# A change to a kernel

A Trainium2 kernel in raw Bass. Each change is traced through the code before it is run; then its result is given, and at the end why.

## The inputs

From the reference program:

~~~python
kernel_name = 'mk_perceiver_d1_seqx_r8_b7f3fa'
~~~

The reference program's inputs, by name, type and shape:

~~~text
x: float32 [16, 64, 128]
ctx_1024: float32 [16, 1601, 128]
L0_xattn_Wq: float32 [128, 128]
L0_xattn_bq: float32 [128]
L0_xattn_Wk: float32 [128, 128]
L0_xattn_bk: float32 [128]
L0_xattn_Wv: float32 [128, 128]
L0_xattn_bv: float32 [128]
L0_xattn_Wo: float32 [128, 128]
L0_xattn_bo: float32 [128]
L0_attn_ln1_w: float32 [128]
L0_attn_ln1_b: float32 [128]
L0_attn_ln2_w: float32 [128]
L0_attn_ln2_b: float32 [128]
L0_attn_in_proj_w: float32 [644, 128]
L0_attn_conv_w: float32 [384, 4]
L0_attn_conv_b: float32 [384]
L0_attn_dt_bias: float32 [4]
L0_attn_A_log: float32 [4]
L0_attn_D_param: float32 [4]
L0_attn_norm_w: float32 [256]
L0_attn_out_proj_w: float32 [128, 256]
L0_attn_fc_w: float32 [512, 128]
L0_attn_fc_b: float32 [512]
L0_attn_proj_w: float32 [128, 512]
L0_attn_proj_b: float32 [128]
L0_ffn_centroid: float32 [8, 128]
L0_ffn_Wg: float32 [8, 128, 342]
L0_ffn_bg: float32 [8, 342]
L0_ffn_W1: float32 [8, 128, 342]
L0_ffn_b1: float32 [8, 342]
L0_ffn_W2: float32 [8, 342, 128]
L0_ffn_b2: float32 [8, 128]
~~~

## The kernel

This version passes the check below. Parts that the changes do not touch are left out, as marked.

~~~python
from contextlib import ExitStack
import concourse.bass as bass
from concourse import mybir
ALU = mybir.AluOpType
ACT = mybir.ActivationFunctionType
AX = mybir.AxisListType
F32 = mybir.dt.float32
BF16 = mybir.dt.bfloat16
P = 128
B, LQ, LK = 16, 64, 1601
H, HD = 16, 8
T = B * LQ
NT = T // P
EPS = 1e-5
G = 4
GH = H // G
PAIR = 2 * HD
TERM = 3 * PAIR
HALVES = (0, 64)
NK = (LK + P - 1) // P
CH = 401
LKP = NK * P
LKS = 1632
VW, VH = GH * HD + 2, GH - 1
# ... lines 25 to 34 stand in the diff
V_BK, V_BQ, V_LN1W, V_LN1B, V_LN2W, V_LN2B = 0, 1, 5, 6, 7, 8
V_CW, V_CB, V_D, V_NW, V_FCB = 9, 21, 24, 26, 28
V_BQL = 32
NV = 36
R_BV, R_BO, R_PB, R_ALOG, R_DTB = 0, 128, 256, 384, 388
NR = 392
MH = 4
E, NH, HT = 8, 3, 114
DT_LAST = 15
def keys_of(k):
    return min(P, LK - k * P)
def units_at(i, k):
    found = []
    for b in (i + 1, i + 2):
        lead = {1: 0, 2: 3}.get(b)
        found += [(b, u) for u in range(16) if 1 <= b < B and NK * i + k == (
            NK * (b - 2) + UNIT_STEPS[u] if lead is None else NK * (b - 1) - lead + (lead + 8) * u // 16)]
    return found
def sums_at(i, k):
    return [(b, s) for b in (i - 1, i) if b >= 0 for s in range(NK) if NK * (b - i) + SUM_STEPS[s] == k]
def keys_at(i, k):
# ... lines 56 to 62 stand in the diff
    found += [("s", p, at - 5 * p) for p in range(3) if at in (5 * p, 5 * p + 1)]
    return found + [("o", p, 0) for p in range(3) if at == 5 * p + 4]
TOKENS = (0, P, 512, T)
SPARE_FIRST = [("v", 0, j) for j in range(4)] + [("k", 1, c) for c in range(4)] + [("x", 1, 0), ("x", 2, 0)]
SPARE_FIRST += [("q", 1, 0), ("q", 1, 1)]
SPARE_LATER = [("q", 1, 2), ("q", 1, 3)] + [("v", 1, 0), ("v", 1, 1), ("q", 2, 0), ("q", 2, 1), ("v", 1, 2),
               ("v", 1, 3), ("q", 2, 2), ("q", 2, 3)] + [("k", 2, c) for c in range(4)]
SPARE = {what: n for n, what in enumerate(SPARE_FIRST + SPARE_LATER)}
QUERIES_OF = {2: ("q", 1, G - 1), 8: ("q", 2, G - 1)}
LATE_Q = [what for what in SPARE_FIRST + SPARE_LATER if what[0] == "q"]
def ring_order():
    order = [("k", 0, 0), ("k", 0, 1), ("x", 0, 0), ("q", 0, 0)]
    order += [("m", 0, u) for u in range(16)] + [("t", 0, 0), ("v", 2, 0), ("v", 2, 1)]
    for i in range(B):
        for k in range(NK):
            order += [("k",) + half for half in keys_at(i, k) if half[1] == 0]
            order += [("m",) + unit for unit in units_at(i, k)[:1]]
            if k == V_STEP and 0 < i < B - 2:
                order += [("v", i + 2, half) for half in range(2)]
            order += [("k",) + half for half in keys_at(i, k) if half[1] == 1]
            order += [("m",) + unit for unit in units_at(i, k)[1:]]
            if k == turn_step(i) and i + 1 < B:
                order += [("t", i + 1, 0)]
            order += [what for what in tail_at(i, k) if what[0] != "w" and what[2] == 0]
    return order
# ... lines 88 to 94 stand in the diff
EMPTIED = {what: emptied(what) for what in ring_order()}
HOLDERS = ring_order()
def spend(pe, out, lhs, rhs, times):
    for _ in range(times):
        pe.matmul(out, lhs, rhs, start=True, stop=True)
def attention(nc, A, keep):
    with ExitStack() as ctx:
        def sb(name, shape, dt=F32):
            return ctx.enter_context(nc.sbuf_tensor(name, shape, dt))
        def pb(name, shape, dt=F32):
            return ctx.enter_context(nc.psum_tensor(name, shape, dt))
        def sem(name):
            return ctx.enter_context(nc.semaphore(name))
        wq = sb("wq", [P, G, P])
        wkv = sb("wkv", [P, 2, P])
        wkv_hi = sb("wkv_hi", [P, 2, P], BF16)
        wkv_lo = sb("wkv_lo", [P, 2, P], BF16)
        one = sb("one", [P, 1])
        nident = sb("nident", [P, P])
        bq_exp = sb("bq_exp", [P, G])
        stats = sb("stats", [P, NT, 6])
        mean_var = sb("mean_var", [P, NT, 2])
        rstd = sb("rstd", [P, NT])
        shift_x = sb("shift_x", [P, NT])
        xn = sb("xn", [P, NT, P])
        xnT = sb("xnT", [P, T])
        root_of_one = sb("root_of_one", [P, 1])
        q_terms = sb("q_terms", [P, G, T], BF16)
        ctx_in = sb("ctx_in", [P, 2, LK])
        ctx_hi = sb("ctx_hi", [P, 2, LKP], BF16)
        ctx_lo = sb("ctx_lo", [P, 2, LKP], BF16)
        k_full = sb("k_full", [P, 4 * CH])
        k_hi = sb("k_hi", [P, LKS], BF16)
        k_lo = sb("k_lo", [P, LKS], BF16)
        k_stack = sb("k_stack", [P, NSLOT, G, LKS], BF16)
        q_cur = sb("q_cur", [P, NQ, G, 2, LQ], BF16)
        values = sb("values", [P, NSLOT, NK, G * VW])
        probs = sb("probs", [P, NPROB, H * LQ])
        half_max = sb("half_max", [P, 2, 2, G, 4])
        row_max = sb("row_max", [P, 16])
        ones_in = sb("ones_in", [2 * NSLOT * G, LKS], BF16)
        shift_hi = sb("shift_hi", [16, P], BF16)
        shift = sb("shift", [16, P], BF16)
        o_tok, oT = xn[:, 0:4, :], xn[:, 4:8, :]
        sel_in = xnT[0:3 * MH, 0:MH * P]
        o_rden = sb("o_rden", [P, 2, H])
        wide = pb("wide", [P, 2, 1024])
        score = pb("score", [P, NSCORE, 512])
        sums = pb("sums", [P, 512])
        q_full = keep.sums
        s_x = sem("s_x")
        s_const = sem("s_const")
        s_wkv = sem("s_wkv")
        s_later = sem("s_later")
        s_ctx = [sem(f"s_ctx{i}") for i in range(2)]
        s_ones = sem("s_ones")
        s_one = sem("s_one")
        s_wsplit = sem("s_wsplit")
        s_init = sem("s_init")
        s_stat = sem("s_stat")
        s_sqrt = sem("s_sqrt")
        s_xn = sem("s_xn")
        s_norm = sem("s_norm")
        s_head = sem("s_head")
        s_low0 = sem("s_low0")
        s_klo0 = sem("s_klo0")
        s_ident = sem("s_ident")
        s_wq = sem("s_wq")
        s_nident = sem("s_nident")
        s_qhigh0 = sem("s_qhigh0")
        s_qlow = sem("s_qlow")
        s_spare = sem("s_spare")
        s_spare_out = sem("s_spare_out")
        s_first = sem("s_first")
        s_splithi = sem("s_splithi")
        s_split = sem("s_split")
        s_wide = sem("s_wide")
        s_by_act = sem("s_by_act")
        s_by_dve = sem("s_by_dve")
        s_khi0 = sem("s_khi0")
        s_khi = sem("s_khi")
        s_klo = sem("s_klo")
        s_stack = [[sem(f"s_stack{i}_{pair}") for pair in range(2)] for i in range(NSLOT)]
# ... lines 178 to 184 left out
        s_pv = sem("s_pv")
# ... lines 186 to 197 left out
        def is_empty(e, what):
            act_did, count = EMPTIED[what]
            e.wait_ge(s_by_act if act_did else s_by_dve, count)
# ... lines 201 to 205 left out
        def filled(e, what):
            e.wait_ge(s_wide, RING[what] + 1)
            return RING[what] % 2
# ... lines 209 to 215 left out
        def stack_lies(e, b, pair):
            e.wait_ge(s_stack[b % NSLOT][pair], N_STACK * (b // NSLOT + 1))
        @block.sync
        def _(sp):
# ... lines 220 to 232 left out
            def at_step(i, k):
                if i >= 1:
                    sp.wait_ge(s_score, 2 * (NK * i + k))
# ... lines 236 to 257 left out
            def stack(i, b):
                n = b % NSLOT
                if b >= NSLOT:
                    sp.wait_ge(s_score, 2 * NK * (b - NSLOT + 1))
# ... lines 262 to 277 left out
            def load_experts(i, k, m, r):
                if m < 2:
                    sp.wait_ge(s_split, B - 1)
# ... lines 281 to 287 left out
            for i in range(-2, B):
                if i == -2:
                    first_stack()
                elif i + 2 < B:
# ... lines 292 to 298 left out
                if 4 <= i + 5 < B:
                    load(i, i + 5, (0, 1))
                if i == B - 4:
                    sp.dma_start(sel_in, A["sel"].rearrange("k h c -> k (h c)")).then_inc(s_selin, 16)
                if i == B - 4:
# ... lines 304 to 306 left out
                if i == B - 3:
# ... lines 308 to 310 left out
                if 1 <= i + 1 < B:
                    put_shift(i + 1)
                if 4 <= i + 5 < B:
                    load(i, i + 5, (2, 3))
                if i == B - 4:
                    for r in range(1, 4):
                        load_experts(i, 9 + r, 1, r)
                if i == B - 3:
# ... lines 319 to 322 left out
        def _(pool):
# ... lines 324 to 359 left out
            def lay_queries(b):
                if b >= NQ:
                    pool.wait_ge(s_score, 2 * NK * (b - NQ + 1))
# ... lines 363 to 381 left out
            for what in LATE_Q[0:G]:
# ... lines 383 to 386 left out
            for what in LATE_Q[G:]:
                low_queries(what)
            for i in range(B):
                if i + 4 < B:
                    split(i + 4)
                if i + PREFETCH < B:
# ... lines 393 to 422 left out
        def _(pe):
# ... lines 424 to 437 left out
            def first_queries():
                w = half_free(pe, ("q", 0, 0))
                is_empty(pe, ("x", 0, 0))
                for g in range(G):
                    last = pe.matmul(wide[:, w, P * g:P * g + P], wq[:, g, :], xnT[:, 0:P], start=True, stop=True)
                last.then_inc(s_wide, 1)
            def make_spare(what):
                kind, b, j = what
                out = fill_spare(what)
                if kind == "v":
                    for k in range(4 * j, min(4 * j + 4, NK)):
# ... lines 449 to 452 left out
                elif kind == "k":
# ... lines 454 to 458 left out
                elif kind == "x":
# ... lines 460 to 466 left out
            def keys(b, half):
# ... lines 468 to 472 left out
                for c in range(2):
                    at = CH * (2 * half + c)
                    last = product3(wide[:, w, 512 * c:512 * c + CH], wkv_hi[:, 0, :], wkv_lo[:, 0, :],
                                    ctx_hi[:, n, at:at + CH], ctx_lo[:, n, at:at + CH])
                last.then_inc(s_wide, 1)
            def vals(b, half):
                n, w = b % 2, half_free(pe, ("v", b, half))
                for k in range(7 * half, 7 + 6 * half):
                    at = P * (k - 7 * half)
                    ks = slice(k * P, k * P + P)
                    last = product3(wide[:, w, at:at + P], ctx_hi[:, n, ks], ctx_lo[:, n, ks],
                                    wkv_hi[:, 1, :], wkv_lo[:, 1, :])
                last.then_inc(s_wide, 1)
            def maxima(b, u):
                g, part = u // 4, u % 4
                n, w = b % NSLOT, half_free(pe, ("m", b, u))
# ... lines 489 to 493 left out
                for p, half in enumerate(HALVES):
                    last = pe.matmul(wide[:, w, 512 * p:512 * p + CH],
# ... lines 496 to 498 left out
            def turn_max(b):
                w = half_free(pe, ("t", b, 0))
                pe.wait_ge(s_rowmax, 2 * (b + 1))
                pe.matmul(wide[0:16, w, 0:P], row_max[:, :], nident[:], start=True, stop=True).then_inc(s_wide, 1)
            def turn_sums(p, t):
# ... lines 504 to 507 left out
                for j in range(GH):
                    at = P * (GH * t + j)
                    last = pe.transpose(wide[:, w, at:at + P],
# ... lines 511 to 513 left out
            def turn_tokens(p):
                w = half_free(pe, ("o", p, 0))
                pe.wait_ge(s_otok, p + 1)
                for t in range(2):
                    last = pe.transpose(wide[:, w, P * t:P * t + P], o_tok[:, 2 * (p % 2) + t, :], keep.ident[:])
                last.then_inc(s_wide, 1)
            def project_tokens(p):
# ... lines 521 to 524 left out
                for t in range(2):
                    last = pe.matmul(wide[:, w, 512 + P * t:512 + P * t + P], oT[:, 2 * (p % 2) + t, :], keep.wo[:],
                                     start=True, stop=True)
                last.then_inc(s_att, 1)
            def scores(b, k):
                n, m, step = b % NSLOT, keys_of(k), NK * b + k
# ... lines 531 to 534 left out
                if step == 0:
                    pe.wait_ge(s_spare_out, len(SPARE))
                if 2 * step + 1 >= NSCORE:
                    pe.wait_ge(s_exp, 2 * step + 1 - NSCORE + 1)
                for g in range(G):
                    for p, half in enumerate(HALVES):
                        last = pe.matmul(score[0:m, (2 * step + p) % NSCORE, P * g:P * g + P],
                                         k_stack[half:half + TERM + 2, n, g, k * P:k * P + m],
                                         q_cur[half:half + TERM + 2, b % NQ, g].rearrange("p h q -> p (h q)"),
                                         start=True, stop=True)
                        if g == G - 1:
                            last.then_inc(s_score, 1)
            def sum_values(b, k):
                n, m, slot = b % NSLOT, keys_of(k), (NK * b + k) % NPROB
                if k == 0:
                    if b < 2:
                        spare_emptied(pe, ("v", b, 3))
                    else:
                        is_empty(pe, ("v", b, 1))
                    if b:
                        pe.wait_ge(s_sums, b)
                pe.wait_ge(s_exp, 2 * (NK * b + k) + 2)
                for c, (first, heads) in enumerate(((0, VH), (VH, 1))):
                    for g in range(G):
                        q = (GH * g + first) * LQ
                        last = pe.matmul(sums[32 * g:32 * g + 32, first * LQ:(first + heads) * LQ],
                                         values[0:m, n, k, VW * g + 2 * c:VW * g + 2 * c + 32],
                                         probs[0:m, slot, q:q + heads * LQ],
                                         start=(k == 0 and c == 0), stop=(k == NK - 1), skip_group_check=True)
                last.then_inc(s_pv, 1)
            pe.wait_ge(s_wsplit, 2)
            pe.wait_ge(s_init, 3)
            keys(0, 0)
            keys(0, 1)
            pe.wait_ge(s_ident, 16)
            w = half_free(pe, ("x", 0, 0))
            turned_tokens(wide[:, w, :], 0).then_inc(s_wide, 1)
            pe.wait_ge(s_wq, 16)
            first_queries()
            for what in SPARE_FIRST:
                make_spare(what)
            for u in range(16):
                maxima(0, u)
                if u < 10:
                    make_spare(SPARE_LATER[u])
                elif u >= 12:
                    make_spare(SPARE_LATER[u - 2])
            pe.wait_ge(s_nident, 16)
            turn_max(0)
            for half in range(2):
                vals(2, half)
            for i in range(B):
                for k in range(NK):
                    scores(i, k)
                    units = units_at(i, k)
                    for b, half in keys_at(i, k):
                        if half == 0:
                            keys(b, half)
                    if k in SUMS_BEFORE_MAXIMA:
                        for b, s in sums_at(i, k):
                            sum_values(b, s)
                    if units:
                        maxima(*units[0])
                    if k == V_STEP and 0 < i < B - 2:
                        for half in range(2):
                            vals(i + 2, half)
                    for b, half in keys_at(i, k):
                        if half == 1:
                            keys(b, half)
                    if k not in SUMS_BEFORE_MAXIMA:
                        for b, s in sums_at(i, k):
                            sum_values(b, s)
                    for unit in units[1:]:
                        maxima(*unit)
                    if k == turn_step(i) and i + 1 < B:
                        turn_max(i + 1)
                    for kind, p, t in tail_at(i, k):
                        if kind == "s":
                            turn_sums(p, t)
                        elif kind == "o":
# ... lines 615 to 620 stand in the diff
            spend(pe, wide[:, RING["s", 2, 0] % 2, 0:512], ctx_hi[:, 0, 0:P], ctx_hi[:, 0, P:P + 512], 9)
        @block.scalar
        def _(act):
            for to, of in ((keep.vecs, A["vecs"]), (keep.marks, A["marks"])):
                act.dma_start(to[:], of).then_inc(s_const, 16)
            act.dma_start(keep.ident[:], A["ident"]).then_inc(s_ident, 16)
            act.dma_start(wq[:], A["wq"]).then_inc(s_wq, 16)
            act.dma_start(nident[:], A["nident"]).then_inc(s_nident, 16)
            act.wait_ge(s_one, 1)
            nc.scalar.activation(root_of_one[:], one[:], ACT.Sqrt)
            for half, there in enumerate((s_head, s_ctx[0])):
                ks = slice(2 * CH * half, min(2 * CH * half + 2 * CH, LK))
                act.wait_ge(there, 16)
                nc.scalar.copy(ctx_hi[:, 0, ks], ctx_in[:, 0, ks]).then_inc(s_first, 1)
            def first_keys(half):
                w = filled(act, ("k", 0, half))
                nc.scalar.activation(k_hi[:, 2 * CH * half:2 * CH * half + 2 * CH].rearrange("p (c k) -> p c k", c=2),
                                     wide[:, w, :].rearrange("p (c k) -> p c k", c=2)[:, :, 0:CH], ACT.Identity,
                                     bias=keep.vecs[:, V_BK:V_BK + 1]).then_inc(s_khi0, 1)
            def normalise(t):
                nc.scalar.activation(xn[:, t, :], keep.x[:, t, :], ACT.Identity, bias=shift_x[:, t:t + 1],
                                     scale=rstd[:, t:t + 1]).then_inc(s_xn, 1)
            def first_high():
                w = filled(act, ("q", 0, 0))
                for g in range(G):
                    last = nc.scalar.activation(q_terms[:, g, 0:P], wide[:, w, P * g:P * g + P], ACT.Identity,
                                                bias=keep.vecs[:, V_BQL + g:V_BQL + g + 1],
                                                scale=keep.marks[:, M_LOW:M_LOW + 1])
                last.then_inc(s_qhigh0, 1)
            def empty_spare(what):
                kind, b, j = what
                spare_made(act, what)
                src = spare_bank(what)
                if kind == "v":
                    nk = min(4, NK - 4 * j)
                    to = values[:, b % NSLOT, 4 * j:4 * j + nk, :].rearrange("p k (g c) -> p k g c", g=G)
                    for k in range(nk):
                        last = nc.scalar.copy(to[:, k, :, 1:VW - 1],
                                              src[:, P * k:P * k + P].rearrange("p (g c) -> p g c", g=G))
                elif kind == "k":
                    if j == 0 and b > 1:
                        act.wait_ge(s_klo, b - 1)
                    last = nc.scalar.activation(k_full[:, CH * j:CH * j + CH], src[:, 0:CH], ACT.Identity,
                                                bias=keep.vecs[:, V_BK:V_BK + 1])
                else:
                    toks = slice(TOKENS[b], TOKENS[b + 1])
                    got = src[:, 0:toks.stop - toks.start]
                    if kind == "x":
                        last = nc.scalar.copy(xnT[:, toks], got)
                    else:
                        nc.scalar.activation(q_terms[:, j, toks], got, ACT.Identity,
                                             bias=keep.vecs[:, V_BQL + j:V_BQL + j + 1],
                                             scale=keep.marks[:, M_LOW:M_LOW + 1]).then_inc(s_qhigh0, 1)
                        act.wait_ge(s_qhigh0, 2 + LATE_Q.index(what))
                        last = nc.scalar.activation(q_full[:, j, toks], got, ACT.Identity,
                                                    bias=keep.vecs[:, V_BQ + j:V_BQ + j + 1])
                last.then_inc(s_spare_out, 1)
            act.wait_ge(s_const, 16 * 2)
            act.wait_ge(s_init, 5)
            first_keys(0)
            first_keys(1)
            act.wait_ge(s_stat, 2 * NT + 2)
            nc.scalar.activation(rstd[:], rstd[:], ACT.Sqrt).then_inc(s_sqrt, 1)
            act.wait_ge(s_norm, 1)
            normalise(0)
            w = filled(act, ("x", 0, 0))
            nc.scalar.copy(xnT[:, 0:P], wide[:, w, 0:P]).then_inc(s_by_act, 1)
            for t in range(1, 4):
                normalise(t)
            first_high()
            for t in range(4, NT):
                normalise(t)
            for what in SPARE_FIRST:
                empty_spare(what)
            nc.scalar.activation(bq_exp[:], keep.vecs[:, V_BQL:V_BQL + G], ACT.Exp)
            for what in SPARE_LATER:
                empty_spare(what)
            act.wait_ge(s_qcur, 2)
            act.wait_ge(s_shift, 1)
            for p, half in enumerate(HALVES):
                act.dma_start(q_cur[half + TERM:half + TERM + 2, 0].rearrange("p g h q -> p (g h q)"),
                              shift[8 * p:8 * p + 8, :]).then_inc(s_shin, 16)
            def keys_out(b, half):
                w = filled(act, ("k", b, half))
                src = wide[:, w, :].rearrange("p (c k) -> p c k", c=2)[:, :, 0:CH]
                if half == 0 and b > 1:
                    act.wait_ge(s_klo, b - 1)
# ... lines 708 to 713 stand in the diff
                    act.wait_ge(s_qlow, len(LATE_Q))
                nc.scalar.copy(keep.sums[:, :, b * LQ:b * LQ + LQ],
                               sums[:, 0:GH * LQ].rearrange("p (j q) -> p j q", j=GH)).then_inc(s_sums, 1)
            for i in range(B):
                for k in range(NK):
                    m, step = keys_of(k), NK * i + k
                    for p in range(2):
                        act.wait_ge(s_score, 2 * step + p + 1)
                        if p == 0 and step >= NPROB:
                            act.wait_ge(s_pv, step - NPROB + 1)
                        nc.scalar.activation(
# ... lines 725 to 732 stand in the diff
            sums_out(B - 1)
            nc.scalar.activation(root_of_one[:], one[:], ACT.Sqrt)
        @block.vector
        def _(dve):
            dve.memset(values[:].rearrange("p n k (g c) -> p (n k g) c", c=VW)[:, :, 0:VW:VW - 1],
                       1.0).then_inc(s_init, 1)
            for buf in (ctx_hi, ctx_lo):
                dve.memset(buf[:, :, LK:LKP], 0.0).then_inc(s_init, 1)
            for buf in (k_hi, k_lo):
                dve.memset(buf[:, LK:LKS], 0.0).then_inc(s_init, 1)
            dve.memset(ones_in[:], 1.0).then_inc(s_init, 1)
            for half, there in enumerate((s_head, s_ctx[0])):
                ks = slice(2 * CH * half, min(2 * CH * half + 2 * CH, LK))
                dve.wait_ge(there, 16)
                dve.wait_ge(s_first, half + 1)
                dve.tensor_tensor(ctx_lo[:, 0, ks], ctx_in[:, 0, ks], ctx_hi[:, 0, ks],
                                  ALU.subtract).then_inc(s_low0, 1)
            def first_low_keys(half):
                w = filled(dve, ("k", 0, half))
                dve.wait_ge(s_khi0, half + 1)
                ks = slice(2 * CH * half, 2 * CH * half + 2 * CH)
                dve.scalar_tensor_tensor(
                    out=k_lo[:, ks].rearrange("p (c k) -> p c k", c=2),
                    in0=wide[:, w, :].rearrange("p (c k) -> p c k", c=2)[:, :, 0:CH],
                    scalar=keep.vecs[:, V_BK:V_BK + 1], in1=k_hi[:, ks].rearrange("p (c k) -> p c k", c=2),
                    op0=ALU.add, op1=ALU.subtract).then_inc(s_klo0, 1)
                dve.wait_ge(s_klo0, half + 1)
                dve.sem_inc(s_by_dve, 1)
            dve.wait_ge(s_x, 16)
            for t in range(NT):
                dve.bn_stats(stats[:, t, :], keep.x[:, t, :]).then_inc(s_stat, 1)
            dve.wait_ge(s_const, 16 * 2)
            dve.wait_ge(s_init, 6)
            first_low_keys(0)
            for t in range(NT):
                dve.wait_ge(s_stat, t + 1)
                dve.bn_aggr(mean_var[:, t, :], stats[:, t, :]).then_inc(s_stat, 1)
            dve.wait_ge(s_stat, 2 * NT)
            dve.tensor_scalar(rstd[:], mean_var[:, :, 1], EPS, None, ALU.add).then_inc(s_stat, 1)
            dve.wait_ge(s_stat, 2 * NT + 1)
            dve.reciprocal(rstd[:], rstd[:]).then_inc(s_stat, 1)
            dve.wait_ge(s_sqrt, 1)
            dve.scalar_tensor_tensor(out=shift_x[:], in0=mean_var[:, :, 0], scalar=-1.0, in1=rstd[:],
                                     op0=ALU.mult, op1=ALU.mult).then_inc(s_norm, 1)
            first_low_keys(1)
            w = filled(dve, ("q", 0, 0))
            dve.wait_ge(s_qhigh0, 1)
            for g in range(G):
                last = dve.scalar_tensor_tensor(
                    out=q_terms[:, g, 0:P], in0=wide[:, w, P * g:P * g + P],
                    scalar=keep.vecs[:, V_BQ + g:V_BQ + g + 1], in1=q_terms[:, g, 0:P],
                    op0=ALU.add, op1=ALU.subtract)
# ... lines 785 to 792 stand in the diff
            def maximum(b, u):
                w = filled(dve, ("m", b, u))
                dve.tensor_reduce(half_max[:, b % 2, :, u // 4, u % 4],
                                  wide[:, w, :].rearrange("p (c k) -> p c k", c=2)[:, :, 0:CH],
                                  AX.X, ALU.max).then_inc(s_by_dve, 1)
            def row_maxima(b):
                dve.wait_ge(s_by_dve, EMPTIED["m", b, 15][1])
                if b:
                    dve.wait_ge(s_wide, RING["t", b - 1, 0] + 1)
                for p in range(2):
                    dve.tensor_reduce(row_max[:, 8 * p:8 * p + 8].rearrange("p (a g) -> p a g", a=2),
                                      half_max[:, b % 2, p].unsqueeze(1).to_broadcast([P, 2, G, 4]),
                                      AX.X, ALU.max).then_inc(s_rowmax, 1)
            def shifts(b):
                w = filled(dve, ("t", b, 0))
                if b:
                    dve.wait_ge(s_shin, 32 * b)
                dve.tensor_copy(shift_hi[:, :], wide[0:16, w, 0:P]).then_inc(s_neg, 1)
                dve.wait_ge(s_neg, b + 1)
                dve.scalar_tensor_tensor(out=shift[:, :], in0=shift_hi[:, :],
                                         scalar=keep.marks[0:16, M_SIGN:M_SIGN + 1], in1=wide[0:16, w, 0:P],
                                         op0=ALU.mult, op1=ALU.add).then_inc(s_shift, 1)
                dve.wait_ge(s_shift, b + 1)
                dve.sem_inc(s_by_dve, 1)
            small = [0]
            def count(ins):
                small[0] += 1
                ins.then_inc(s_small, 1)
            def settle():
                dve.wait_ge(s_small, small[0])
            def divide(p):
                w, both = filled(dve, ("s", p, 0)), slice(2 * (p % 2), 2 * (p % 2) + 2)
                r = o_rden[:].rearrange("p t (g j) -> p t g j", j=GH)
                o = o_tok[:, both, :].rearrange("p t (g j c) -> p t g j c", g=G, j=GH)
                raw = wide[:, w, :].rearrange("p (t j g c) -> p t g j c", t=2, j=GH, g=G)
                if p == 0:
                    dve.wait_ge(s_later, 7 * 16)
                if p >= 2:
                    dve.wait_ge(s_wide, RING["o", p - 2, 0] + 1)
                count(dve.reciprocal(r[:, :, :, 0:VH], raw[:, :, :, 0:VH, 0]))
                count(dve.reciprocal(r[:, :, :, VH], raw[:, :, :, VH, 31]))
                settle()
                for j in range(GH):
                    at = 1 + HD * j - 2 * (j // VH)
                    count(dve.tensor_tensor(o[:, :, :, j, :], raw[:, :, :, j, at:at + HD],
                                            r[:, :, :, j].unsqueeze(3).to_broadcast([P, 2, G, HD]), ALU.mult))
                settle()
                dve.sem_inc(s_by_dve, 1)
                dve.tensor_tensor(o_tok[:, both, :], o_tok[:, both, :],
                                  keep.rows[:, R_BV:R_BV + P].unsqueeze(1).to_broadcast([P, 2, P]),
                                  ALU.add).then_inc(s_otok, 1)
            def tokens_out(p):
                w = filled(dve, ("o", p, 0))
                if p >= 2:
                    dve.wait_ge(s_att, p - 1)
                dve.tensor_copy(oT[:, 2 * (p % 2):2 * (p % 2) + 2, :].rearrange("p t c -> p (t c)"),
                                wide[:, w, 0:2 * P]).then_inc(s_oturned, 1)
            def residual(p):
                w, both = RING["o", p, 0] % 2, slice(2 * p, 2 * p + 2)
                if p == 0:
                    dve.wait_ge(s_xbias, 1)
                dve.wait_ge(s_att, p + 1)
                count(dve.tensor_tensor(keep.x[:, both, :], keep.x[:, both, :],
                                        wide[:, w, 512:512 + 2 * P].rearrange("p (t c) -> p t c", t=2), ALU.add))
                settle()
                dve.sem_inc(s_by_dve, 1)
                for t in range(2 * p, 2 * p + 2):
                    count(dve.bn_stats(keep.stats[:, t, :], keep.x[:, t, :]))
            def last_moments():
                settle()
                for t in range(4):
                    count(dve.bn_aggr(keep.mean_var[:, t, :], keep.stats[:, t, :]))
                settle()
                var, a, both, w = (keep.mean_var[:, 0:4, 1], keep.rstd12[:, 0, 0:4], keep.rstd12[:, 1, 0:4],
                                   keep.var12[:, 0:4])
                count(dve.tensor_scalar(a, var, EPS, None, ALU.add))
                settle()
                count(dve.reciprocal(a, a))
                settle()
                count(dve.tensor_tensor(w, var, a, ALU.mult))
                settle()
                count(dve.tensor_scalar(w, w, EPS, None, ALU.add))
                settle()
                count(dve.reciprocal(w, w))
                settle()
                count(dve.tensor_tensor(both, w, a, ALU.mult))
            for u in range(16):
                maximum(0, u)
            row_maxima(0)
            shifts(0)
            for half in range(2):
                vals_out(2, half)
            for i in range(B):
                for k in range(NK):
                    units = units_at(i, k)
                    for b, u in units[:1]:
# ... lines 889 to 897 stand in the diff
                            row_maxima(b)
                    if k == turn_step(i) and i + 1 < B:
                        shifts(i + 1)
                    for kind, p, t in tail_at(i, k):
                        if kind == "s":
                            if t == 1:
                                divide(p)
                        elif kind == "o":
                            tokens_out(p)
                        else:
                            residual(p)
            last_moments()
            dve.wait_ge(s_by_dve, EMPTIED["o", 2, 0][1])
            dve.wait_ge(s_small, small[0])
def mamba_mlp(nc, A, keep):
    with ExitStack() as ctx:
        def sb(name, shape, dt=F32):
            return ctx.enter_context(nc.sbuf_tensor(name, shape, dt))
        def pb(name, shape, dt=F32):
            return ctx.enter_context(nc.psum_tensor(name, shape, dt))
        def sem(name):
            return ctx.enter_context(nc.semaphore(name))
        rows, vecs, ident = keep.rows, keep.vecs, keep.ident
        o_tok = sb("o_tok2", [P, 2, P])
        o_rden = sb("o_rden2", [P, 2, H])
        oT = sb("oT2", [P, 2, P])
        x1 = keep.x
        u = sb("u", [P, NT, P])
        v = sb("v", [P, NT, P])
        vT = sb("vT", [P, T])
        stats, mean_var, rstd12, var12 = keep.stats, keep.mean_var, keep.rstd12, keep.var12
        rstd = sb("rstd2", [P, NT])
        conv = sb("conv", [P, 4, T])
        xbc = sb("xbc", [P, 4, T])
        zg = sb("zg", [P, 2, T])
        dt_x = sb("dt_x", [P, NT, MH])
        dt_a = sb("dt_a", [P, NT, MH])
        dt_e = sb("dt_e", [P, NT, MH])
        dt_u = sb("dt_u", [P, NT, MH])
        dt_l = sb("dt_l", [P, NT, MH])
        dt_m = sb("dt_m", [P, NT, MH])
        dt = sb("dt", [P, NT, MH])
        decay = sb("decay", [P, NT, MH])
        a_exp = sb("a_exp", [P, MH])
        sel, ident_bf, delta, wout_n = keep.sel, keep.ident_bf, keep.delta, keep.wout
        decay_parts = sb("decay_parts", [P, NT, 3 * MH], BF16)
        decay_rest = sb("decay_rest", [P, NT, MH])
        decayT = sb("decayT", [3 * MH, T], BF16)
        decay_all = sb("decay_all", [P, 2, 8 * LQ])
        gain = sb("gain", [P, 2, 8 * LQ])
        mix = sb("mix", [P, NT, MH, LQ])
        root_of = sb("root_of", [P, 1])
        y = sb("y", [P, 2, T])
        rms = sb("rms", [P, NT])
        y1 = sb("y1", [P, NT, P])
        ones = sb("ones", [P, 1])
        dtx = keep.sums[:, 0:2, :].rearrange("p c (t k) -> p (c t) k", k=2 * P)
        y_sq = keep.sums[:, 2:4, :]
        hid = conv
        ps = pb("ps", [P, 3, 1024])
        pt = pb("pt", [P, 2, 512])
        names = ("w turn o ot otc att x1 st var sq u ln vt vtc dtp dts dte mm conv silu zin zsil "
                 "ones dp dpt dpc tsp cen dots tap bc bcc scan cb mix xt dtx ya yc ysq out r rq y1 "
                 "fc gelu pr")
        s = {n: sem("t_" + n) for n in names.split()}
        block = ctx.enter_context(nc.Block())
        def tok(t):
            return slice(t * P, t * P + P)
        def half(h):
            return slice(512 * h, 512 * h + 512)
        def bank(n):
            return ps[:, n // 2, half(n % 2)] if n < 6 else pt[:, n - 6, :]
        MM_BANK = ((2, 3, 4), (5, 0, 1))
        Z_BANK = ((4, 7), (6, 5))
        FC_BANK = ((2, 3, 4, 6), (7, 0, 1, 5))
        TURN_BANK = (4, 6)
        CB_SLOT, YA_SLOT = 2, (0, 1)
        SPREAD_BANK = (2, 3, 2, 3)
        RMS_BANK = (0, 7)
        def cb_out(t):
# ... lines 978 to 1183 left out
        def _(act):
# ... lines 1185 to 1200 left out
            nc.scalar.copy(oT[:].rearrange("p t c -> p (t c)"), bank(6)[:, 0:2 * P]).then_inc(s["otc"], 1)
# ... lines 1202 to 1205 left out
            def conv_silu(h):
                for c in range(4):
                    act.wait_ge(s["conv"], 3 * h + min(c, 2) + 1)
                    m, src = (P, conv[:, c, half(h)]) if c < 2 else (64, conv[64 * (c - 2):64 * (c - 1), 2, half(h)])
                    nc.scalar.activation(xbc[0:m, c, half(h)], src, ACT.Silu).then_inc(s["silu"], 1)
# ... lines 1211 to 1228 left out
            nc.scalar.copy(decayT[:], ps[0:3 * MH, 1, :]).then_inc(s["dpc"], 1)
            gate_silu(0)
            act.wait_ge(s["ones"], 1)
            for c in range(4):
# ... lines 1233 to 1237 left out
                nc.scalar.copy(decay_all[:, c % 2, :], bank(SPREAD_BANK[c])).then_inc(s["bcc"], 1)
# ... lines 1239 to 1262 left out
            for h in range(2):
                root(5 + h, rstd[:, 4 * h:4 * h + 4])
                if h == 0:
                    act.wait_ge(s["vt"], 5)
                    nc.scalar.copy(keep.tT[:, half(0)], bank(TURN_BANK[0])).then_inc(s["vtc"], 1)
            act.wait_ge(s["vt"], 6)
            nc.scalar.copy(keep.tT[:, half(1)], bank(TURN_BANK[1])).then_inc(s["vtc"], 1)
        @block.vector
        def _(dve):
# ... lines 1272 to 1281 left out
            def moments(src, h, ahead=None):
                for t in range(4 * h, 4 * h + 4):
                    if ahead:
                        ahead(t)
                    count(dve.bn_stats(stats[:, t, :], src[:, t, :]))
# ... lines 1287 to 1290 left out
            def norm_request(src, h, ahead=None):
                moments(src, h, ahead)
# ... lines 1293 to 1295 left out
            def norm_apply(src, h, n, scales):
                dve.wait_ge(s["sq"], n)
                for t in range(4 * h, 4 * h + 4):
                    dve.tensor_scalar(v[:, t, :], src[:, t, :], mean_var[:, t, 0:1], scales[:, t:t + 1],
                                      ALU.subtract, ALU.mult).then_inc(s["ln"], 1)
            dve.memset(ones[:], 1.0).then_inc(s["ones"], 1)
            def divide_last():
                dve.wait_ge(s["turn"], 1)
                r = o_rden[:].rearrange("p t (g j) -> p t g j", j=GH)
                o = o_tok[:].rearrange("p t (g j c) -> p t g j c", g=G, j=GH)
                raw = ps[:, 1, :].rearrange("p (t j g c) -> p t g j c", t=2, j=GH, g=G)
# ... lines 1307 to 1309 left out
                for j in range(GH):
                    at = 1 + HD * j - 2 * (j // VH)
                    count(dve.tensor_tensor(o[:, :, :, j, :], raw[:, :, :, j, at:at + HD],
                                            r[:, :, :, j].unsqueeze(3).to_broadcast([P, 2, G, HD]), ALU.mult))
# ... lines 1314 to 1341 left out
            def convolve(h, c):
                dve.wait_ge(s["tap"], 3 * h + c + 1)
                src = bank(MM_BANK[h][c]).rearrange("p (b q) -> p b q", q=LQ)
                dst = conv[:, c, half(h)].rearrange("p (b q) -> p b q", q=LQ)
                cw = vecs[:, V_CW + 4 * c:V_CW + 4 * c + 4]
                for k in range(1, 4):
                    settle()
                    ins = dve.scalar_tensor_tensor(out=dst[:, :, k:], in0=src[:, :, 0:LQ - k],
                                                   scalar=cw[:, 3 - k:4 - k], in1=dst[:, :, k:],
# ... lines 1351 to 1480 left out
def experts(nc, A, keep, out):
    with ExitStack() as ctx:
# ... lines 1483 to 1647 left out
        def _(act):
            def route(step):
# ... lines 1650 to 1652 left out
                if step == 3:
                    act.wait_ge(s["weT"], 1)
                    for h in range(2):
                        nc.scalar.copy(weT[:, 4 * h:4 * h + 4, :].rearrange("p t c -> p (t c)"),
                                       small[0:E, h, :]).then_inc(s["wtc"], 1)
            def high(e, h, par, n):
                act.wait_ge(s["hid"], e * 6 + (3 * h + n + 3))
                nc.scalar.copy(hid_hi[:, par, h, n, :], hid[:, n, :]).then_inc(s["hi"], 1)
            def gates(e, h, par, prev, before):
                if h == 0:
                    nc.scalar.copy(gate_bias[:, par, :], bgu[:, bass.ds(e, 1), 0, :].rearrange(
# ... lines 1664 to 1810 left out
def lay_out(a):
# ... lines 1812 to 1814 left out
    wq = np.zeros((P, G, 2, 4, 2, HD), f)
    bq = np.zeros((2, 4, 2, HD, G), f)
    wq[:, :, :, :3] = g["xattn_Wq"].T.reshape(P, G, 2, 1, 2, HD)
    bq[:, :3] = g["xattn_bq"].reshape(G, 2, 1, 2, HD).transpose(1, 2, 3, 4, 0)
# ... lines 1819 to 1830 left out
    vecs = np.concatenate([
        cols(bk.reshape(-1)), bq.reshape(P, G), cols(g["attn_ln1_w"]), cols(g["attn_ln1_b"]),
        cols(g["attn_ln2_w"]), cols(g["attn_ln2_b"]), conv, cols(g["attn_conv_b"]),
        cols(np.repeat(g["attn_D_param"], 64)), cols(g["attn_norm_w"]), cols(g["attn_fc_b"]),
        np.where(marks[:, M_LOW:M_LOW + 1] > 0, bq.reshape(P, G), 0).astype(f)], 1)
# ... lines 1836 to 1838 left out
    return {
# ... lines 1840 to 1849 left out
        "wq": wq.reshape(P, G, P),
# ... lines 1851 to 1861 left out
def kernel(**inputs):
# ... lines 1863 to 1867 left out
    aps = {k: nc.dram_tensor(f"in_{k}", v.shape, F32, kind="ExternalInput").ap()
           for k, v in arrays.items()}
    out = nc.dram_tensor("out_0", (T, P), F32, kind="ExternalOutput").ap()
    program(nc, aps, out)
    r = run_bass_kernel_spmd(nc, [{f"in_{k}": v for k, v in arrays.items()}], core_ids=[0])
    return np.asarray(r.results[0]["out_0"]).reshape(B, LQ, P)
~~~

## The check

Each version is built for the chip and then run in the instruction-level simulator with its race detector on. The run must end, and the outputs must be finite and agree with the reference within bounds. A version can fail by a data race, a semaphore race, a deadlock, NaN or inf, wrong values, a read of memory that it has not written, or a refusal by the build. The simulator fills memory that was never written with NaN and refuses most reads of bytes that still belong to an earlier tile. The race detector takes semaphore waits and drains, with what follows from them, as order. Queue order serves between TensorE's matmuls and transposes, except in the row-tile case below; on another engine it does not order a compute instruction's write after an earlier compute instruction's read, whatever the distance. It also counts as data races, when nothing orders them, two engines on one PSUM bank and 32-partition quadrant, reads included; two matmuls from different row tiles of one tiling mode into one bank and quadrant; and two Pool instructions in which different Q7 cores both read or both write the same 16 partitions, the cores being counted from each operand's start partition. A wait on an engine's compute instruction covers its earlier compute instructions. Most reads of SBUF or PSUM bytes last written under another tensor's name are refused, padding included.

## Change 1, to the kernel above

~~~diff
--- before.py
+++ after.py
@@ -25,10 +25,10 @@
 NPROB, NSCORE, NSLOT, NQ = 4, 3, 3, 4
 PREFETCH = 3
 M_LOW, M_SIGN, M_FIRST = 2, 3, 4
-V_STEP, K_STEPS = 5, (4, 7)
-UNIT_STEPS = (8, 9, 9, 10, 11, 12, 13, 13, 14, 15, 15, 16, 17, 18, 19, 20)
-SUM_STEPS = (2, 2, 3, 4, 6, 6, 8, 9, 10, 11, 12, 13, 14)
-SUMS_BEFORE_MAXIMA = (1, 3, 10)
+V_STEP, K_STEPS = 3, (7, 8)
+UNIT_STEPS = (8, 10, 10, 11, 12, 13, 13, 14, 15, 17, 17, 17, 18, 19, 20, 21)
+SUM_STEPS = (4, 4, 5, 5, 6, 7, 9, 10, 11, 12, 13, 14, 15)
+SUMS_BEFORE_MAXIMA = (1, 2, 5, 6, 11)
 P_STEPS, C_STEPS = (3, 6), (8, 9, 11, 12)
 TAIL = 10
 NSPARE = 4
@@ -56,7 +56,7 @@
     steps = K_STEPS if i else (9, 11)
     return [(i + PREFETCH, steps.index(k))] if k in steps and i + PREFETCH < B else []
 def turn_step(i):
-    return 8 if i else 10
+    return 9 if i else 10
 def tail_at(i, k):
     at = NK * (i - B + 2) + k - TAIL
     found = [("w", p, 0) for p in range(3) if at == 5 * p + 5]
@@ -88,7 +88,7 @@
 RING = {what: n for n, what in enumerate(ring_order())}
 def by_act(what):
     kind, b, _ = what
-    return kind == "x" or kind == "k" and b > 0
+    return kind == "x" or kind == "k" and b > 0 or kind == "v" and b > 2
 def emptied(what):
     n = sum(by_act(o) == by_act(what) for o in ring_order()[:RING[what] + 1])
     return by_act(what), n
@@ -615,6 +615,7 @@
                             turn_tokens(p)
                         else:
                             project_tokens(p)
+            sum_values(B - 1, NK - 3)
             sum_values(B - 1, NK - 2)
             sum_values(B - 1, NK - 1)
             is_empty(pe, ("s", 2, 0))
@@ -708,6 +709,13 @@
                 nc.scalar.activation(k_full[:, 2 * CH * half:2 * CH * half + 2 * CH].rearrange(
                     "p (c k) -> p c k", c=2), src, ACT.Identity,
                     bias=keep.vecs[:, V_BK:V_BK + 1]).then_inc(s_by_act, 1)
+            def vals_out(b, half):
+                w, nk = filled(act, ("v", b, half)), 7 - half
+                if half == 0:
+                    act.wait_ge(s_pv, NK * (b - NSLOT + 1))
+                src = wide[:, w, 0:P * nk].rearrange("p (k g c) -> p k g c", k=nk, g=G)
+                dst = values[:, b % NSLOT, 7 * half:7 * half + nk, :].rearrange("p k (g c) -> p k g c", g=G)
+                nc.scalar.copy(dst[:, :, :, 1:VW - 1], src).then_inc(s_by_act, 1)
             def sums_out(b):
                 act.wait_ge(s_pv, NK * (b + 1))
                 if b == 0:
@@ -725,8 +733,11 @@
                             probs[0:m, step % NPROB, :].rearrange("r (g p c) -> r p g c", g=G, p=2)[:, p],
                             score[0:m, (2 * step + p) % NSCORE, :].rearrange("r (g c) -> r g c", g=G), ACT.Exp,
                             scale=HD ** -0.5).then_inc(s_exp, 1)
-                        if i >= 1 and k == 1 and p == 0:
+                        if i >= 1 and k == 2 and p == 1:
                             sums_out(i - 1)
+                        if k == V_STEP and 0 < i < B - 2 and p == 1:
+                            for half in range(2):
+                                vals_out(i + 2, half)
                         for b, half in keys_at(i, k):
                             if half == p:
                                 keys_out(b, half)
@@ -785,8 +796,6 @@
             last.then_inc(s_by_dve, 1)
             def vals_out(b, half):
                 w, nk = filled(dve, ("v", b, half)), 7 - half
-                if half == 0 and b >= NSLOT:
-                    dve.wait_ge(s_pv, NK * (b - NSLOT + 1))
                 src = wide[:, w, 0:P * nk].rearrange("p (k g c) -> p k g c", k=nk, g=G)
                 dst = values[:, b % NSLOT, 7 * half:7 * half + nk, :].rearrange("p k (g c) -> p k g c", g=G)
                 dve.tensor_copy(dst[:, :, :, 1:VW - 1], src).then_inc(s_by_dve, 1)
@@ -889,9 +898,6 @@
                         maximum(b, u)
                         if u == 15:
                             row_maxima(b)
-                    if k == V_STEP and 0 < i < B - 2:
-                        for half in range(2):
-                            vals_out(i + 2, half)
                     for b, u in units[1:]:
                         maximum(b, u)
                         if u == 15:
~~~

### Trace

1. Hunks in order.
 - Constants: `V_STEP` 5→3, `K_STEPS` (4,7)→(7,8), new `UNIT_STEPS`, `SUM_STEPS` and `SUMS_BEFORE_MAXIMA`. They place the keys, values, maxima and value sums; buffers `wide`, `sums`, `probs`, `values`.
 - `turn_step` 8→9: `row_max` turn, `shift`.
 - `by_act`: also `kind == "v" and b > 2`; counts of `s_by_act` and `s_by_dve`.
 - PE tail: `sum_values(B - 1, NK - 3)` added.
 - Scalar: new `vals_out`, with a wait on `s_pv`.
 - Scalar loop: `sums_out(i - 1)` moves to k=2, p=1; `vals_out(i + 2, half)` is called at `V_STEP`, p=1.
 - Vector: `vals_out` loses its `s_pv` wait, and its calls in the loop go.

2. Are all 13 sums issued once and in order? `NK` = (1601+127)//128 = 13. For b=i the steps give k=4: s0,s1; 5: s2,s3; 6: s4; 7: s5; 9: s6; 10: s7; 11: s8; 12: s9. In the next trip k=0: s10; 1: s11; 2: s12. For b=15 that leaves s10, s11 and s12 after the loop. The three tail calls NK-3, NK-2 and NK-1 are exactly those, so `s_pv` reaches 208 as `sums_out(15)` needs.

3. Does the probs ring of 4 deadlock? The exp of step n waits `s_pv >= n - 3`, so sum n-4 must be issued. Scores of step n+1 wait `s_exp >= 2n+1`, the first exp of step n. Hence sum s must come no later than step s+4. The list against s+4: 4/4, 4/5, 5/6, 5/7, 6/8, 7/9, 9/10, 10/11, 11/12, 12/13, 13/14, 14/15, 15/16. All hold. s0 is tight: at k=4 PE issues scores, one maximum, then s0. Of the ring, that maximum needs only holders emptied by Vector, or by Scalar at its step 3. Scalar reaches the step-4 exp after that, so no cycle arises. For the last step, 207, `s_pv >= 204` is s8 of b=15, issued at k=11.

4. Is `sums` read while it is rewritten? `sums_out(i-1)` waits `s_pv >= 13*i`. s12 of i-1 goes out at PE step k=2, which is in `SUMS_BEFORE_MAXIMA`. Exp 2, p=1 needs only its scores, so Scalar gets there and is released. The next write into the bank, s0 of b=i at k=4, waits `s_sums >= b`. The bank is handed over by semaphores both ways.

5. Do ring order and PE order agree? Ring: half-0 keys, first unit, values at `V_STEP`, half-1 keys, other units, turn, tail. PE has the same order, with sums between, which hold no half of `wide`. At i=1, k=3 unit (2,9) falls in too (10 + 99//16 = 16 = 13+3), and both orders place it before v(3,0) and v(3,1).

6. Does Scalar empty in the order its counts assume? In trip i it does v(i+2,0), v(i+2,1) at k=3, then k(i+3,0) at k=7, p=0 and k(i+3,1) at k=8, p=1. The ring lists these in the same order. In trip 0 it has only keys(3) at 9 and 11. v(2,·) stays with Vector because b=2 fails `b > 2`; Vector still calls `vals_out(2, half)` before the loop. v(3)…v(15) belong to i=1…13, matching `0 < i < B - 2`. In trip 15 there are neither keys nor values.
 `is_empty(pe, ("v", b, 1))` picks the semaphore from `EMPTIED`, so b=2 waits on Vector and b=3 on Scalar.

7. Are bytes of `values` overwritten too soon? v(b) goes into slot b%3, last read by the sums of b-3 = i-1. The new wait is `NK * (b - NSLOT + 1)` = 13*i, all sums through i-1. For b=3 it is 13, for b=8 78, for b=15 169. Half 1 follows that wait on the same queue. The slot's old writer (Scalar spare copies for 0 and 1, Vector for 2) was waited for by PE before those sums, so the `s_pv` wait orders it as well. Columns 1..32 are written; the ones at 0 and 33 remain. The removed Vector wait applied only for b≥3, which Vector no longer writes.

8. Can this new wait stall? s12 of i-1 is issued at PE k=2, ahead of vals at k=3. Scalar empties after exp 3, p=1, whose scores are issued before the vals. PE's later units may wait for that emptying, but Scalar does not need them. Closed.

9. Is the Scalar copy legal? Source is PSUM `wide`, fp32, 7*128=896 columns, or 768 for half 1; destination SBUF. The source is dense, and the destination k step 136 equals 4*34, so k and g lie at one step. The Trainium skill's PSUM page lets ScalarE read PSUM, and collisions go by bank and quadrant. Each half of `wide` is two banks, so Vector reading the other half meets no shared bank.

10. Do maxima, turn and stack fit? Unit 15 is at 21, i.e. k=8 of i=b-1; the turn is at k=9. For b=2 the last unit is 20, k=7 of i=1; b=1 ends at k=7 of trip 0 with its turn at 10. At k=8 units are (i+1,15), then (i+2,0). Vector runs `row_maxima(i+1)` in the first block. Writing `half_max[(i+2)%2]` against the reads of `row_maxima(i)`: `shifts(i)` waited for the turn, which waited `s_rowmax`, in trip i-1. Ordered. The three units at k=4 split 1+2 in ring, PE and Vector alike.

11. Do the keys suffer from moving? `keys_out(b,0)` keeps `s_klo >= b-1`. Keys(i+3) at 7 and 8 still precede the stack in SP's trip i+1 and the first maximum at trip i+1, k=8. `vals(i+2)` now comes earlier, so the reuse of its ctx slot by `split(i+4)` is released earlier. The waits inside pool's split, `half_free` and stack are left out; no printed line shows a fixed count that the changed ring would upset.

12. Does the attention tail read early? turn_sums p=0 starts at i=14, k=10; p=1 at i=15, k=2; p=2 at k=7. They take batches 0-3, 4-7 and 8-11, all copied out by trip 13 (batch 11 at i=12, k=2).

13. The riskiest access is Scalar writing `values` slot b%3 at k=3; `act.wait_ge(s_pv, NK * (b - NSLOT + 1))` closes it, and PE's read is closed by the recomputed `is_empty`. No fault was found in the printed lines; the remaining risk lies in omitted Pool waits on `s_by_act`. A pass is forecast.

Verdict before the run: it passes the check (chance of passing: 83 in 100).

### Result

The version passed the check. It also gave the right result on a Trainium2 chip.

## Why change 1 passed

A near version deadlocked:

~~~text
DeadlockException: Deadlock detected!
simulate(): machine quiescent with 8 timeline(s) still parked — deadlock:
  The program has branches, so an instruction said to be still to come may never run.
  Core 0: ACT is stuck at I-7818 (TensorCopy, kernel.py:722): s_pv (Sem146) is 207 and must be >= 208. Everything found on this core that adds to it has run; PE I-6480 (Matmult, kernel.py:560) is the last in program order.
[cut]
~~~

From that version to this one:

~~~diff
--- before.py
+++ after.py
@@ -616,4 +616,5 @@
                         else:
                             project_tokens(p)
+            sum_values(B - 1, NK - 3)
             sum_values(B - 1, NK - 2)
             sum_values(B - 1, NK - 1)
@@ -739,5 +740,5 @@
                                 vals_out(i + 2, half)
                         for b, half in keys_at(i, k):
-                            if half == 1 - p:
+                            if half == p:
                                 keys_out(b, half)
             sums_out(B - 1)
~~~

The easiest place to break was the end of the value sums. `SUM_STEPS` now ends in 13, 14, 15, and `sums_at` turns every step of 13 or more into a step of the next trip. Three sums of each batch, s10, s11 and s12, therefore fall into trip i+1; the old tuple deferred only two, its 13 and 14. Batch 15 has no next trip. Its loop issues s0 to s9, which brings `s_pv` to 195 + 10 = 205, and the three calls after the loop bring it to 208.

`sums_out(B - 1)` waits `act.wait_ge(s_pv, NK * (b + 1))`, which is 13 * 16 = 208. `sum_values(B - 1, NK - 3)` supplies the missing sum.

The near version lacks that call. Its message has ACT at a TensorCopy with `s_pv` at 207 and 208 needed, and says that everything found to add to it has run. That is 205 plus the two older calls; the copy is the one in `sums_out`, the only printed ACT wait for 208.

The rule comes from the code: one `s_pv` increment per `sum_values`, and a final wait for all 208. The probs ring did not expose the gap earlier, because the last exp needs only 204. The rewrite of `values` is held by `act.wait_ge(s_pv, NK * (b - NSLOT + 1))`; a version without that line was not run.

The trace in hindsight. The forecast was right. Step 2 decided it: it found s10, s11 and s12 of batch 15 outside the loop and matched them to the three tail calls and to 208, the count on which the near version stopped at 207. Step 5 is incomplete: at i=1, k=3 unit (2,10) also falls in, since 110//16 = 6, and goes after the values. Step 13 names the `values` slot as the riskiest access, while the near version broke at the tail. Step 11 rested on left-out lines for `split`, `half_free` and the stack; the pass settles, for the simulator run, step 13's doubt about omitted Pool waits on `s_by_act`.

To carry over. When a change to a software-pipelined schedule defers more steps into the next trip, count the steps that the last trip leaves over and match them to the calls after the loop and to the final semaphore wait.
